# A change to a kernel

A Trainium2 kernel in raw Bass. Each change is traced through the code before it is run; then its result is given, and at the end why.

## The inputs

From the reference program:

~~~python
kernel_name = 'mk_audio_tower_d1_tok_audfeat256_r4_011a84'
~~~

The reference program's inputs, by name, type and shape:

~~~text
x: float32 [8, 375, 64]
L0_tok_l_in_w: float32 [192, 64]
L0_tok_l_in_b: float32 [192]
L0_tok_l_out_w: float32 [64, 64]
L0_tok_l_out_b: float32 [64]
L0_tok_ln1_g: float32 [64]
L0_tok_ln1_b: float32 [64]
L0_tok_ff_w1: float32 [256, 64]
L0_tok_ff_b1: float32 [256]
L0_tok_ff_w2: float32 [64, 256]
L0_tok_ff_b2: float32 [64]
L0_tok_ln2_g: float32 [64]
L0_tok_ln2_b: float32 [64]
L0_tok_m_in_w: float32 [192, 64]
L0_tok_m_in_b: float32 [192]
L0_tok_m_out_w: float32 [64, 64]
L0_tok_m_out_b: float32 [64]
L0_attn_W_Q: float32 [64, 64]
L0_attn_W_K: float32 [64, 64]
L0_attn_W_V: float32 [64, 64]
L0_ffn_Wq_pk: float32 [64, 512]
L0_ffn_pk_keys: float32 [2, 64, 8, 32]
L0_ffn_Wq: float32 [64, 512]
L0_ffn_keys_table: float32 [32768, 64]
L0_ffn_values_table: float32 [32768, 64]
L0_ffn_Wo: float32 [512, 64]
~~~

## The kernel

This version passes the check below. Parts that the changes do not touch are left out, as marked.

~~~python
from contextlib import ExitStack
import concourse.bass as bass
from concourse import mybir
import numpy as np
ALU = mybir.AluOpType
ACT = mybir.ActivationFunctionType
AX = mybir.AxisListType
F32 = mybir.dt.float32
F32R = mybir.dt.float32r
F16 = mybir.dt.float16
BF16 = mybir.dt.bfloat16
B, L, D = 8, 375, 64
NPAIR = B // 2
KSIZE = 32
LOUT = L - KSIZE + 1
NF = L // 2 + 1
S = NF + 1
XCH = 3
XROWS = L // XCH
H = 8
DH = D // H
QT = ((0, 95), (95, 94))
EPS = 1e-5
TT = ((0, 128), (128, 128), (256, 88))
NT = len(TT)
DFF = 4 * D
NKEY = 64
# ... lines 28 to 34 left out
CONST = {}
# ... lines 36 to 51 left out
def audio_tower(nc, consts, xrows, xcols, weights, biases, pkw, wq, wo, tables, out):
    with ExitStack() as ctx:
        def sb(name, shape, dt=F32):
            return ctx.enter_context(nc.sbuf_tensor(name, shape, dt))
        ps = ctx.enter_context(nc.psum_tensor("ps", [128, 8, 512], F32))
        hT = sb("hT", [128, NPAIR, LOUT])
        cst = sb("cst", [128, NCONST])
        x2T = sb("x2T", [128, NPAIR, LOUT])
        def const(name):
            return cst[:, CONST[name][0]:CONST[name][1]]
        def weight(name):
            return wts[:, WT[name][0]:WT[name][1]]
        def bias(name):
            return bia[:, BIAS[name]:BIAS[name] + 1]
# ... lines 66 to 72 left out
def token_mixer(nc, ps, hT, const, weight, bias, epst, cst, wts, bia, consts, xrows, xcols, weights, biases,
                pkw, wf, sel, eyeb, causb):
    with ExitStack() as ctx:
        def sb(name, shape, dt=F32):
            return ctx.enter_context(nc.sbuf_tensor(name, shape, dt))
        def sem(name):
            return ctx.enter_context(nc.semaphore(name))
        pkw_sb = sb("pkw_sb", [DKEY, 2, H, 128])
        s_load, wf_zeroed, wf_mm, wf_ready, cast_done = sem("s_load"), sem("wf_zeroed"), sem("wf_mm"), sem("wf_ready"), sem("cast_done")
        xr = sb("xr", [XROWS, XCH, B * D])
# ... lines 83 to 85 left out
        src = sb("src", [128, NPAIR, S])
        qT = sb("qT", [128, NPAIR, S])
        kT = sb("kT", [128, NPAIR, S])
# ... lines 89 to 100 stand in the diff
        cen = sb("cen", [128, NPAIR, S])
        sqr = sb("sqr", [128, NPAIR, S])
        rstd = sb("rstd", [128, NPAIR, S])
        hff = sb("hff", [128, 2, 2, NPAIR * S])
        q2 = sb("q2", [128, NPAIR])
        q2z = sb("q2z", [128, NPAIR, 32])
        s2 = sb("s2", [128, S])
# ... lines 108 to 115 left out
        win = sb("win", [128, 2, NPAIR, L])
        s_const, s_dft, s_sel, s_x, s_xT, s_w = sem("s_const"), sem("s_dft"), sem("s_sel"), sem("s_x"), sem("s_xT"), sem("s_w")
# ... lines 118 to 126 stand in the diff
        ff1_mm, relu_done, ff2_mm = sem("ff1_mm"), sem("relu_done"), sem("ff2_mm")
        kv2_mm, q2_mm, kv2_ready, q2_ready, q2z_ready = sem("kv2_mm"), sem("q2_mm"), sem("kv2_ready"), sem("q2_ready"), sem("q2z_ready")
        s2_mm, soft2, p2_mm, p2T_ready, o2_mm, om_done, o2_ready, tau_mm = (
# ... lines 130 to 136 stand in the diff
        with nc.Block() as block:
            @block.sync
            def _(sp_):
                for count, n in AHEAD.items():
# ... lines 141 to 151 left out
                sp_.wait_ge(s_load, 16)
            @block.gpsimd
# ... lines 154 to 191 stand in the diff
                nc.gpsimd.tensor_copy(eyeb[:, :], const("eye")).then_inc(cast_done, 1)
                nc.gpsimd.tensor_copy(causb[:, :], const("causal")).then_inc(cast_done, 1)
            @block.tensor
            def _(pe):
                def layer_norm(k, x, ready, n_ready, n):
                    for g in range(2):
                        pe.wait_ge(ready, n_ready + g)
                        nc.tensor.matmul(ps[:, g, 0:2 * S], const("mean"), x[:, two[g], :], start=True, stop=True).then_inc(mean_mm, 1)
# ... lines 200 to 213 left out
                for g in range(2):
                    nc.tensor.matmul(ps[:, 4 + g, 0:2 * S], weight("q1"), src[:, two[g], :], start=True, stop=True).then_inc(qk_mm, 1)
                for g in range(2):
                    nc.tensor.matmul(ps[:, 6 + g, 0:2 * S], weight("k1"), src[:, two[g], :], start=True, stop=True).then_inc(qk_mm, 1)
                for kt, (k0, kn) in enumerate(QT):
                    for p in range(NPAIR):
# ... lines 220 to 254 stand in the diff
                scores(0, 0)
                scores(0, 1)
                with pe.Fori(0, NPAIR // 2) as pp:
                    for par in range(2):
                        p = pp * 2 + par
                        for t in range(8):
                            pe.wait_ge(exp_done, 8 * p + t + 1)
                            if t == 6:
                                pe.wait_ge(qz_ready, 2 * p + 4)
                                pe.wait_ge(kp_ready, p + 2)
                            if t < 6:
# ... lines 266 to 290 stand in the diff
                            nc.tensor.matmul(ps[:, bank, 0:2 * S], weight("f1")[64 * b2:64 * b2 + 64, 128 * hf:128 * hf + 128],
                                             x1[64 * b2:64 * b2 + 64, two[g], :], start=True, stop=True).then_inc(ff1_mm, 1)
                for g in range(2):
                    for b2 in range(2):
                        pe.wait_ge(relu_done, 8)
                        for hf in range(2):
                            mm = nc.tensor.matmul(ps[64 * b2:64 * b2 + 64, 4 + g, 0:2 * S], weight("f2")[:, 64 * hf:64 * hf + 64],
                                                  hff[:, b2, hf, 2 * S * g:2 * S * (g + 1)], start=(hf == 0), stop=(hf == 1))
# ... lines 299 to 317 left out
                    mm = nc.tensor.transpose(ps[0:kn, 2 + kt, 0:128], s2[:, k0:k0 + kn], const("eye"))
# ... lines 319 to 334 left out
            def _(act):
# ... lines 336 to 349 left out
                nc.scalar.activation(src[:, :, 1:S], amp[:, :, :], ACT.Sqrt).then_inc(amp_done, 1)
                nc.scalar.preload_act_table_set("natural_log_exp_and_others")
                act.wait_ge(s_w, 32)
                for g in range(2):
                    act.wait_ge(qk_mm, g + 1)
                    nc.scalar.activation(qT[:, two[g], :], bank2(4 + g), ACT.Identity, bias=bias("bq1")).then_inc(q_ready, 1)
# ... lines 356 to 394 stand in the diff
                for g in range(2):
                    act.wait_ge(kv2_mm, g + 1)
                    nc.scalar.activation(kT[:, two[g], :], bank2(4 + g), ACT.Identity, bias=bias("bk2")).then_inc(kv2_ready, 1)
                act.wait_ge(kv2_mm, 4)
                for kt in range(2):
                    nc.scalar.activation(vt[0:QT[kt][1], kt, :], ps[0:QT[kt][1], kt, :], ACT.Copy).then_inc(kv2_ready, 1)
                act.wait_ge(soft2, 2)
                nc.scalar.activation(s2[:, :], ps[:, 7, 0:S], ACT.Exp, bias=m2[:, 1:2], scale=DH ** -0.5,
                                     accum_out=z2[:, 0:1]).then_inc(soft2, 1)
# ... lines 404 to 414 left out
            def _(dve):
# ... lines 416 to 432 left out
                for p in range(NPAIR):
                    dve.wait_ge(sq_done, p + 1)
                    V.tensor_tensor(amp[:, p, :], sq[:, p, 0:NF], sq[:, p, NF:2 * NF], ALU.add).then_inc(power_done, 1)
# ... lines 436 to 438 left out
                V.tensor_tensor(src[:, :, :], src[:, :, :], const("pe")[:, None, :].to_broadcast([128, NPAIR, S]), ALU.add).then_inc(src_done, 1)
                dve.wait_ge(s_w, 32)
# ... lines 441 to 458 stand in the diff
                row_max(0, 0)
                row_max(1, 1)
                with dve.Fori(0, NPAIR // 2) as pp:
                    for par in range(2):
                        p = pp * 2 + par
                        def copy_turned(t):
# ... lines 465 to 482 stand in the diff
                    V.scalar_tensor_tensor(x1[:, two[g], :], bank2(4 + g), bias("fb2"), x1[:, two[g], :], ALU.add, ALU.add).then_inc(res_done, 1)
                layer_norm(1, bias("g2"), bias("b2"))
                dve.wait_ge(q2_mm, 1)
                V.tensor_scalar(q2[:, :], ps[:, 6, 0:NPAIR], bias("bq2"), None, ALU.add).then_inc(q2_ready, 1)
                dve.wait_ge(q2_ready, 1)
                dve.wait_ge(zero_done, 3)
                V.tensor_tensor(q2z[:, :, 0:2 * H], q2[:, :, None].to_broadcast([128, NPAIR, 2 * H]),
# ... lines 490 to 543 left out
def retention_and_keys(nc, ps, hT, x2T, epst, cst, const, weight, wf, sel, eyeb, causb, wq, wo, tables, out):
    with ExitStack() as ctx:
        def sb(name, shape, dt=F32):
            return ctx.enter_context(nc.sbuf_tensor("k_" + name, shape, dt))
        def sem(name):
            return ctx.enter_context(nc.semaphore("k_" + name))
        NDC = NCH // 2
        WINDOW = (0, 2, 3, 1)
        STEPS = 6 + 6 + 6 + 1 + 3 + 3 + 3
        SPLIT = (1, 3)
        SPLITS = [d for d in range(NDC) if d % 4 in SPLIT]
        NSPLIT = len(SPLITS)
        NPART = 2 * NSPLIT // 8
# ... lines 557 to 559 left out
        MID0, MID1 = 6, 7
# ... lines 561 to 566 left out
        xs = sb("xs", [128, LOUT])
        sS = sb("sS", [128, NT, 2, NKEY])
# ... lines 569 to 591 left out
        P = cst[:, CONST["cos"][0]:CONST["decay"][1]].rearrange("p (t s) -> p t s", t=NT)
        nmax = sb("nmax", [128, NT])
        zz = sb("zz", [128, NT])
        rz = sb("rz", [128, NT])
        PT = cst[:, CONST["sel"][0]:CONST["sel"][0] + NT * LOUT].rearrange("p (t s) -> p t s", t=NT)
        def pairs_of(t):
            return t.rearrange("p r k s -> p (r k) s")
        cen, sqr, rstd, rcos = [pairs_of(W[:, 2 * k:2 * k + 2, :, :]) for k in range(4)]
        raw = W[:, 0:4, :, :].rearrange("p (w r) k s -> p w (r k) s", w=2)
# ... lines 601 to 607 stand in the diff
        high_done, low_done = sem("high_done"), sem("low_done")
        s_wo, s_out, passed = sem("s_wo"), sem("s_out"), sem("passed")
        zeroed, bank_zeroed, y_mm0, y_ready0 = sem("zeroed"), sem("bank_zeroed"), sem("y_mm0"), sem("y_ready0")
        mean_mm, cen_done, sqr_done, var_mm, log_done, rlog_done, ln_done = (
            sem("r_mean_mm"), sem("r_cen"), sem("r_sqr"), sem("r_var_mm"), sem("r_log"), sem("r_rstd"), sem("r_ln"))
        raw_mm, raw_ready, rot_mm, cos_done, sin_done, rot_ready = (
            sem("r_raw_mm"), sem("r_raw_ready"), sem("r_rot_mm"), sem("r_cos"), sem("r_sin"), sem("r_rot"))
        v_mm, v_ready, score_mm, dec_ready, ret_mm, ret_done = (
            sem("r_v_mm"), sem("r_v_ready"), sem("r_score_mm"), sem("r_dec"), sem("r_ret_mm"), sem("r_ret"))
        xs_ready, sim_mm, sim_ready, top_step, cand_step, mx_ready, floor_step, thr_step, rel_ready, ecs_ready, z_step, z_done, rz_z, gain_ready = (
# ... lines 618 to 625 left out
        s_mm, nmax_done, p_done, rz_ready, pn_ready, pt_mm, pt_ready, pt1_ready = (
# ... lines 627 to 629 left out
        AHEAD = {q_mm: 1, gain_ready: 1, main_done: 8, y_done: 1}
# ... lines 631 to 640 left out
        def part_of(t, slot, pair, half):
            if isinstance(pair, int):
                at = (2 * pair + half) * NPART
                return t[:, slot, at:at + NPART, :]
            return t[:, slot, bass.ds(pair * (2 * NPART) + half * NPART, NPART), :]
        def rows_of(slot, pair, half):
            first = FIRST_ROW[half]
            if isinstance(pair, int):
                return tab[:, slot, 8 * pair + first:8 * pair + first + NPART, :]
# ... lines 650 to 655 stand in the diff
                    body.head(hh, slot)
                    with eng.Fori(0, NPAIR) as pair:
# ... lines 658 to 661 left out
        with nc.Block() as block:
            @block.sync
            def _(sync):
# ... lines 665 to 681 left out
                def turn_scores(n, par):
                    wait_alone(sync, low_step, n + 1)
                    for odd, done in ((0, x_even), (1, x_odd)):
                        for t, (t0, m) in enumerate(TT):
                            rows = -(-m // 16) * 16
# ... lines 687 to 712 left out
            def _(pe):
                mm_, tr_ = nc.tensor.matmul, nc.tensor.transpose
                eye = const("eye")
                for p in range(NPAIR):
                    nc.tensor.matmul(ps[:, p, 0:LOUT], const("mean"), hT[:, p, :], start=True, stop=True).then_inc(mean_mm, 1)
                for p in range(NPAIR):
                    pe.wait_ge(sqr_done, p + 1)
                    nc.tensor.matmul(ps[:, 4 + p, 0:LOUT], const("mean"), sqr[:, p, :], start=True, stop=True).then_inc(var_mm, 1)
                def second_mean(p):
                    pe.wait_ge(ret_done, p + 1)
                    if p == 0:
                        pe.wait_ge(sin_done, 2 * NPAIR)
# ... lines 725 to 731 stand in the diff
                    for p in range(NPAIR):
                        pe.wait_ge(ln_done, p + 1)
                        if w == 1:
                            pe.wait_ge(log_done, NPAIR)
                        nc.tensor.matmul(ps[:, 4 * w + p, 0:LOUT], weight(("rq", "rk")[w]), x2T[:, p, :],
# ... lines 737 to 748 left out
                def retention_scores(p):
# ... lines 750 to 753 left out
                    for t, (t0, n) in enumerate(TT):
                        if p > 0 and t < 2:
                            pe.wait_ge(dec_ready, 2 * NT * (p - 1) + (2, 6)[t])
                        for b2 in range(2):
                            rows = slice(64 * b2, 64 * b2 + 64)
# ... lines 759 to 762 left out
                def mix(p):
                    if p >= 2:
                        pe.wait_ge(ret_done, p - 1)
                    for t, (t0, n) in enumerate(TT):
                        pe.wait_ge(dec_ready, 2 * NT * p + 2 * t + 2)
                        for b2 in range(2):
                            mm = nc.tensor.matmul(ps[64 * b2:64 * b2 + 64, 6 + p % 2, t0:LOUT],
                                                  rv[0:n, t, 128 * p + 64 * b2:128 * p + 64 * b2 + 64],
                                                  dec[p % 2][0:n, b2, DCOL[t]:DCOL[t] + LOUT - t0], start=(t == 0), stop=(t == NT - 1))
                    mm.then_inc(ret_mm, 1)
                retention_scores(0)
# ... lines 774 to 786 stand in the diff
                        wait_alone(pe, xs_ready, g * 16 + 16)
# ... lines 788 to 794 stand in the diff
                        c = 2 * d + k
                        mm = mm_(ps[:, 2 * (d % 2) + k, 0:LOUT], sel[:, (c // 8) % 2, c % 8, :], X[:, par, c // 8, 0:LOUT], start=True, stop=True)
                    mm.then_inc(log_mm, 1)
                def table_sum(i, slot, par, d):
                    sums = ps[:, 4 + par, 0:LOUT]
                    if d not in SPLITS:
                        at = 8 * WINDOW[d // 4] + 2 * (d % 4)
# ... lines 802 to 805 left out
                    else:
                        q = split_at(d)
                        at = 2 * (WINDOW[d // 4] * len(SPLIT) + SPLIT.index(d % 4))
# ... lines 809 to 834 left out
                def attention_scores(i, pj, pairs):
# ... lines 836 to 843 left out
                    for t, (t0, m) in enumerate(TT):
                        keys = t0 + m
                        bank, c0 = score_area(t, pj)
# ... lines 847 to 849 left out
                def turn_probabilities(i, pj):
                    pe.wait_ge(p_done, i * 3 + 3)
                    for kt, (k0, kn) in enumerate(TT):
                        bank, c0 = ((MID1, 0), (4 + pj, 0), (MID1, LOUT))[kt]
                        for t, (t0, m) in enumerate(TT):
                            if t >= kt:
                                mm = tr_(ps[0:kn, bank, c0 + t0 - k0:c0 + t0 - k0 + m], P[0:m, t, k0:k0 + kn], eye[0:m, 0:m])
                    mm.then_inc(pt_mm, 1)
                def attention_output(i):
                    pe.wait_ge(pt_ready, i + 1)
                    pe.wait_ge(pt1_ready, i + 1)
                    for t, (t0, m) in enumerate(TT):
                        for kt, (k0, kn) in enumerate(TT[:t + 1]):
                            mm = mm_(ps[0:m, MID1, 64 * t:64 * t + 64], PT[0:kn, kt, t0 - k0:t0 - k0 + m], vw[0:kn, kt, :],
# ... lines 864 to 881 stand in the diff
                    if d >= 2:
                        pe.wait_ge(w_done, d - 1)
# ... lines 884 to 889 stand in the diff
                    @staticmethod
                    def head(hh, slot):
# ... lines 892 to 929 left out
            def _(act):
                A = nc.scalar.activation
                def squares(k, p):
                    act.wait_ge(cen_done, NPAIR * k + p + 1)
                    A(sqr[:, p, :], cen[:, p, :], ACT.Square).then_inc(sqr_done, 1)
                def logarithm(k, p):
                    act.wait_ge(var_mm, NPAIR * k + p + 1)
                    A(rstd[:, p, :], ps[:, 5 if k else 4 + p, 0:LOUT], ACT.Ln, bias=epst[:, :]).then_inc(log_done, 1)
                def deviation(k, p):
                    act.wait_ge(log_done, NPAIR * k + p + 1)
                    A(rstd[:, p, :], rstd[:, p, :], ACT.Exp, scale=-0.5).then_inc(rlog_done, 1)
# ... lines 941 to 946 left out
                for w in range(2):
                    for p in range(NPAIR):
                        act.wait_ge(raw_mm, NPAIR * w + p + 1)
                        A(raw[:, w, p, :], ps[:, 4 * w + p, 0:LOUT], ACT.Copy).then_inc(raw_ready, 1)
                for t, (t0, n) in enumerate(TT):
                    act.wait_ge(v_mm, t + 1)
                    A(rv[0:n, t, :], ps[0:n, t, :], ACT.Copy).then_inc(v_ready, 1)
                def copy_similarities(n):
# ... lines 955 to 962 stand in the diff
                    act.wait_ge(thr_step, n * 2 + 2)
                    A(small[:, EDT, :], small[:, DT, :], ACT.Exp).then_inc(ecs_ready, 1)
                def high_part(n):
                    act.wait_ge(clamped, n * 2 + 2)
                    if not isinstance(n, int):
                        act.wait_ge(x_even, n * 48)
                        act.wait_ge(x_odd, n * 48)
                    A(spl[:, :, :, 0, :], aS[:, :, :, :], ACT.Copy).then_inc(high_ready, 1)
# ... lines 971 to 978 left out
                def table_high(slot, loads, pair, half):
                    act.wait_ge(s_tab[slot], loads * 48)
                    o, rows = part_of(tab_high, slot, pair, half), rows_of(slot, pair, half)
# ... lines 982 to 992 left out
                def probabilities(i, pj, t):
                    act.wait_ge(nmax_done, i * 3 + 3)
                    m, (bank, c0) = TT[t][1], score_area(t, pj)
                    A(P[0:m, t, 0:TT[t][0] + m], ps[0:m, bank, c0:c0 + TT[t][0] + m], ACT.Exp, bias=nmax[0:m, t:t + 1],
                      accum_out=zz[0:m, t:t + 1]).then_inc(p_done, 1)
                def copy_turned_probabilities(i):
                    act.wait_ge(pt_mm, i + 1)
                    A(PT[:, 0, :], ps[:, MID1, 0:LOUT], ACT.Copy)
                    A(PT[0:88, 2, 0:88], ps[0:88, MID1, LOUT:LOUT + 88], ACT.Copy).then_inc(pt_ready, 1)
                for pair in range(NPAIR):
                    for half in range(2):
                        table_high(0, 1, pair, half)
# ... lines 1005 to 1024 stand in the diff
                    exponentials(0, d)
# ... lines 1026 to 1192 left out
            def _(dve):
# ... lines 1194 to 1198 left out
                def centred(k, p):
                    dve.wait_ge(mean_mm, NPAIR * k + p + 1)
                    V.tensor_tensor(cen[:, p, :], hT[:, p, :], ps[:, 4 if k else p, 0:LOUT], ALU.subtract).then_inc(cen_done, 1)
                def normed(k, p):
                    dve.wait_ge(rlog_done, NPAIR * k + p + 1)
                    V.tensor_tensor(x2T[:, p, :], cen[:, p, :], rstd[:, p, :], ALU.mult).then_inc(ln_done, 1)
# ... lines 1205 to 1215 left out
                def decay(p):
                    if p >= 2:
                        dve.wait_ge(ret_mm, p - 1)
                    for t, (t0, n) in enumerate(TT):
                        for b2 in range(2):
                            dve.wait_ge(score_mm, 4 * p + (b2 + 1 if t == 0 else 4))
                            V.tensor_tensor(dec[p % 2][0:n, b2, DCOL[t]:DCOL[t] + LOUT - t0],
                                            ps[0:n, 2 * b2 + SBANK[t], SCOL[t]:SCOL[t] + LOUT - t0],
                                            const("decay")[0:n, 0:LOUT - t0], ALU.mult).then_inc(dec_ready, 1)
                def add(p):
                    dve.wait_ge(ret_mm, p + 1)
                    V.tensor_tensor(hT[:, p, :], hT[:, p, :], ps[:, 6 + p % 2, 0:LOUT], ALU.add).then_inc(ret_done, 1)
                decay(0)
                decay(1)
                add(0)
# ... lines 1231 to 1241 stand in the diff
                    else:
                        wait_alone(dve, sim_ready, n + 1)
                    for t, (t0, m) in enumerate(TT):
                        for p in range(2):
                            o = top[0:m, t, p, 8:16] if second else top[0:m, t, p, 0:8]
                            V.max(o, (rp if second else sS)[0:m, t, p, :]).then_inc(top_step, 1)
# ... lines 1248 to 1255 left out
                def sums_max(n, second):
                    if second:
                        wait_alone(dve, top_step, n * STEPS + 25)
                    else:
                        wait_alone(dve, cand_step, n * 2 + 2)
                    for t in range(NT):
                        o = fin[:, t, 8:16] if second else fin[:, t, 0:8]
                        V.max(o, (rc if second else cand)[:, t, :]).then_inc(top_step, 1)
                def sums_drop(n):
                    wait_alone(dve, top_step, n * STEPS + 22)
                    for t in range(NT):
                        V.match_replace(rc[:, t, :], fin[:, t, 0:8], cand[:, t, :], NEG).then_inc(top_step, 1)
                def threshold(n):
                    dve.wait_ge(top_step, n * STEPS + STEPS)
                    dve.wait_ge(floor_step, n * 2 + 2)
                    for t in range(NT):
                        o = V.tensor_scalar(small[:, MX, t:t + 1], fin[:, t, 15:16], small[:, AM, t:t + 1], small[:, FLOOR, t:t + 1],
                                            ALU.add, ALU.max)
                    o.then_inc(mx_ready, 1)
# ... lines 1275 to 1291 left out
                def row_max(i, pj):
                    dve.wait_ge(s_mm, i + 1)
                    for t, (t0, m) in enumerate(TT):
                        bank, c0 = score_area(t, pj)
# ... lines 1296 to 1309 left out
                def chosen(n):
                    dve.wait_ge(mx_ready, n + 1)
                    for t in range(NT):
                        o = V.tensor_scalar(rc[:, t, :], cand[:, t, :], small[:, MX, t:t + 1], None, ALU.is_ge)
                    o.then_inc(z_step, 1)
                def halves(n):
                    halves_max(n, False)
                    halves_drop(n, 0)
                    halves_drop(n, 1)
# ... lines 1319 to 1334 stand in the diff
                    weights(0, d)
                halves(1)
# ... lines 1337 to 1440 left out
    blocks = {
        "q1": _pair(li[:D].T), "k1": _pair(li[D:2 * D].T), "v1": _pair(li[2 * D:].T), "o1": _pair(t["l_out_w"].T),
        "q2": _pair(mi[:D].T), "k2": _pair(mi[D:2 * D].T), "v2": _pair(mi[2 * D:].T), "o2": _pair(t["m_out_w"].T),
        "f1": _twice(t["ff_w1"].T), "f2": t["ff_w2"].T.reshape(2, 128, D).transpose(1, 0, 2).reshape(128, 2 * D),
        "rq": _pair(np.asarray(i["L0_attn_W_Q"])), "rk": _pair(np.asarray(i["L0_attn_W_K"])),
        "rv": _pair(np.asarray(i["L0_attn_W_V"])),
# ... lines 1447 to 1476 left out
~~~

## The check

Each version is built for the chip and then run in the instruction-level simulator with its race detector on. The run must end, and the outputs must be finite and agree with the reference within bounds. A version can fail by a data race, a semaphore race, a deadlock, NaN or inf, wrong values, a read of memory that it has not written, or a refusal by the build. The simulator fills memory that was never written with NaN and refuses most reads of bytes that still belong to an earlier tile.

## Change 1, to the kernel above

~~~diff
--- before.py
+++ after.py
@@ -89,12 +89,13 @@
         vt = sb("vt", [95, 2, NPAIR * 128])
         qz = sb("qz", [128, 2, 2, H, S])
         kp = sb("kp", [128, 2, S])
-        vz = sb("vz", [95, 2, 2, H * (128 + DH)])
+        vz = sb("vz", [95, 2, 2, 2, 2, 4 * (64 + DH)])
         negmax = sb("negmax", [95, 2, 4])
-        ebias = sb("ebias", [95, 2, 4])
-        P = sb("P", [95, 4, 4, S])
-        Z = sb("Z", [95, 4, 4])
-        rz = sb("rz", [95, 4, 4])
+        bo = sb("bo", [128, 1])
+        heads = sb("heads", [128, 2 * H])
+        P = sb("P", [95, 2, 4, S])
+        oz = sb("oz", [128, 2, 2, 95])
+        rz = sb("rz", [128, 2, 95])
         PT = sb("PT", [95, 2, 2, 4 * 95])
         oT = sb("oT", [128, NPAIR, S])
         x1 = sb("x1", [128, NPAIR, S])
@@ -118,9 +119,11 @@
         dft_done, sq_done, power_done, amp_done = sem("dft_done"), sem("sq_done"), sem("power_done"), sem("amp_done")
         last_done, src_done = sem("last_done"), sem("src_done")
         qk_mm, v_mm, q_ready, k_ready, v_ready = sem("qk_mm"), sem("v_mm"), sem("q_ready"), sem("k_ready"), sem("v_ready")
-        qz_ready, score_done, max_done, ebias_done = sem("qz_ready"), sem("score_done"), sem("max_done"), sem("ebias_done")
+        qz_ready, score_done, max_done, bo_mm = sem("qz_ready"), sem("score_done"), sem("max_done"), sem("bo_mm")
+        oz_ready = sem("oz_ready")
+        heads_step = sem("heads_step")
         exp_done, ptr_done, pt0_ready, pt1_ready = sem("exp_done"), sem("ptr_done"), sem("pt0_ready"), sem("pt1_ready")
-        rz_ready, pn_ready, pv_done, oT_ready = sem("rz_ready"), sem("pn_ready"), sem("pv_done"), sem("oT_ready")
+        rz_ready, bo_ready, pv_done, oT_ready = sem("rz_ready"), sem("bo_ready"), sem("pv_done"), sem("oT_ready")
         proj_mm, res_done = sem("proj_mm"), sem("res_done")
         mean_mm, cen_done, sqr_done, var_mm, rstd_done, norm_done, ln_done = (
             sem("mean_mm"), sem("cen_done"), sem("sqr_done"), sem("var_mm"), sem("rstd_done"), sem("norm_done"), sem("ln_done"))
@@ -130,7 +133,7 @@
             sem("s2_mm"), sem("soft2"), sem("p2_mm"), sem("p2T_ready"), sem("o2_mm"), sem("om_done"), sem("o2_ready"), sem("tau_mm"))
         plus_done, tau_step, win_step, tsum_step, mix_done = sem("plus_done"), sem("tau_step"), sem("win_step"), sem("tsum_step"), sem("mix_done")
         zero_done, vz_zeroed, kp_ready, vz_ready, log_done = sem("zero_done"), sem("vz_zeroed"), sem("kp_ready"), sem("vz_ready"), sem("log_done")
-        AHEAD = {pt0_ready: 1, pt1_ready: 1, pv_done: 1, oT_ready: 2}
+        AHEAD = {pt0_ready: 1, pt1_ready: 1, pv_done: 1, oz_ready: 1, oT_ready: 2}
         two = [slice(0, 2), slice(2, 4)]
         def bank2(b, width=S):
             return ps[:, b, 0:2 * width].rearrange("p (a s) -> p a s", a=2)
@@ -154,38 +157,51 @@
             def _(pool):
                 pool.wait_ge(s_xT, 16)
                 nc.gpsimd.tensor_copy(src[:, :, 0:1], xT[:, :, L - 1:L]).then_inc(last_done, 1)
-                nc.gpsimd.memset(vz[:, :, :, :], 0.0).then_inc(vz_zeroed, 1)
+                nc.gpsimd.memset(vz[:, :, :, :, :, :], 0.0).then_inc(vz_zeroed, 1)
+                def head_blocks(rows, par, kt, hf):
+                    return vz[0:rows, par, kt, :, hf, :].rearrange("p b (j x) -> p b j x", j=4)
+                pool.wait_ge(vz_zeroed, 1)
+                for par in range(2):
+                    for kt in range(2):
+                        for hf in range(2):
+                            c0 = 32 - 32 * hf
+                            nc.gpsimd.memset(head_blocks(95, par, kt, hf)[:, :, :, c0:c0 + DH], 1.0).then_inc(vz_zeroed, 1)
                 def feed_keys(par, p):
                     k = kT[:, p, :] if isinstance(p, int) else kT[:, bass.ds(p, 1), :].rearrange("p a s -> p (a s)")
                     nc.gpsimd.tensor_copy(kp[:, par, :], k).then_inc(kp_ready, 1)
                 def feed_values(par, p):
                     for kt, (k0, kn) in enumerate(QT):
-                        blocks = vz[0:kn, par, kt, :].rearrange("p (h x) -> p h x", h=H)
-                        for b2 in range(2):
-                            c0 = 64 * b2
-                            v = vt[0:kn, kt, 128 * p + c0:128 * p + c0 + 64] if isinstance(p, int) else \
-                                vt[0:kn, kt, bass.ds(p * 128 + c0, 64)]
-                            nc.gpsimd.tensor_copy(blocks[:, :, c0:c0 + DH], v.rearrange("p (h d) -> p h d", h=H)).then_inc(vz_ready, 1)
+                        v = vt[0:kn, kt, 128 * p:128 * p + 128] if isinstance(p, int) else vt[0:kn, kt, bass.ds(p * 128, 128)]
+                        for hf in range(2):
+                            c0 = 32 * hf
+                            nc.gpsimd.tensor_copy(head_blocks(kn, par, kt, hf)[:, :, :, c0:c0 + DH],
+                                                  v.rearrange("p (b f j d) -> p b f j d", b=2, f=2, j=4)[:, :, hf]).then_inc(vz_ready, 1)
+                def divide_by_sums(p, qt):
+                    q0, m = QT[qt]
+                    o = oT[:, bass.ds(p, 1), q0:q0 + m].rearrange("p a s -> p (a s)")
+                    pool.wait_ge(rz_ready, 4 * p + (2 * qt + 2))
+                    pool.wait_ge(vz_ready, 4 * p + 8)
+                    for g in range(4):
+                        hf, at = g % 2, 32 * g
+                        a = nc.gpsimd.tensor_tensor(o[at:at + 32], oz[at:at + 32, qt, hf, 0:m], rz[at:at + 32, qt, 0:m], ALU.mult)
+                    a.then_inc(oT_ready, 1)
                 pool.wait_ge(k_ready, 2)
                 feed_keys(0, 0)
                 pool.wait_ge(v_ready, 1)
-                pool.wait_ge(vz_zeroed, 1)
+                pool.wait_ge(vz_zeroed, 9)
                 feed_values(0, 0)
                 with pool.Fori(0, NPAIR // 2) as pp:
                     for par in range(2):
                         p = pp * 2 + par
                         following = (p + 1) % NPAIR
-                        for t in range(8):
-                            n = QT[t // 4][1]
-                            pool.wait_ge(rz_ready, 8 * p + t + 1)
-                            nc.gpsimd.tensor_tensor(P[0:n, t % 4, :, :], P[0:n, t % 4, :, :],
-                                                    rz[0:n, t % 4, :, None].to_broadcast([n, 4, S]), ALU.mult).then_inc(pn_ready, 1)
-                            if t == 2:
-                                pool.wait_ge(score_done, 8 * p + 1)
-                                feed_keys(1 - par, following)
-                            if t == 4:
-                                pool.wait_ge(pv_done, 8 * p + 1)
-                                feed_values(1 - par, following)
+                        pool.wait_ge(score_done, 8 * p + 1)
+                        pool.wait_ge(oT_ready, 2 * p + 2)
+                        feed_keys(1 - par, following)
+                        pool.wait_ge(pv_done, 8 * p + 1)
+                        feed_values(1 - par, following)
+                        for qt in range(2):
+                            divide_by_sums(p, qt)
+                pool.wait_ge(oT_ready, 2 * NPAIR + 2)
                 pool.wait_ge(s_sel, 16)
                 pool.wait_ge(s_const, 16)
                 nc.gpsimd.tensor_copy(sel[:, :, :, :].rearrange("p w c m -> p (w c m)"), const("sel")).then_inc(cast_done, 1)
@@ -220,35 +236,37 @@
                         mm = nc.tensor.matmul(ps[0:kn, kt, 128 * p:128 * p + 128], src[:, p, k0:k0 + kn], weight("v1"),
                                               start=True, stop=True)
                     mm.then_inc(v_mm, 1)
+                nc.tensor.matmul(ps[:, 3, 400:401], weight("o1"), bias("bv1"), start=True, stop=True).then_inc(bo_mm, 1)
                 pe.wait_ge(v_ready, 1)
                 def scores(par, t):
-                    qt, b2, hf = t // 4, (t // 2) % 2, t % 2
+                    qt, j = t // 4, t % 4
                     q0, n = QT[qt]
-                    for j in range(4):
-                        mm = nc.tensor.matmul(ps[0:n, 2 * hf + j // 2, (j % 2) * S:(j % 2 + 1) * S],
-                                              qz[:, par, b2, 4 * hf + j, q0:q0 + n], kp[:, par, :], start=True, stop=True)
+                    for hf in range(2):
+                        for b2 in range(2):
+                            mm = nc.tensor.matmul(ps[0:n, 2 * (t % 2) + b2, hf * S:(hf + 1) * S],
+                                                  qz[:, par, b2, 4 * hf + j, q0:q0 + n], kp[:, par, :], start=True, stop=True)
                     mm.then_inc(score_done, 1)
                 def turn_probabilities(k, t):
-                    hf, n = t % 2, QT[t // 4][1]
-                    pe.wait_ge(pn_ready, k + 1)
+                    n = QT[t // 4][1]
                     pe.wait_ge(pt0_ready, k + 1)
                     pe.wait_ge(pt1_ready, k + 1)
-                    for j in range(4):
-                        for kt, (k0, kn) in enumerate(QT):
-                            mm = nc.tensor.transpose(ps[0:kn, 4 + kt, 95 * j:95 * j + n],
-                                                     P[0:n, t % 4, j, k0:k0 + kn], const("eye")[0:n, 0:n])
+                    for kt, (k0, kn) in enumerate(QT):
+                        for g in range(4):
+                            mm = nc.tensor.transpose(ps[0:kn, 4 + kt, 95 * g:95 * g + n],
+                                                     P[0:n, t % 2, g, k0:k0 + kn], const("eye")[0:n, 0:n])
                     mm.then_inc(ptr_done, 1)
                 def values(k, par, t):
-                    qt, b2, hf = t // 4, (t // 2) % 2, t % 2
+                    qt, j = t // 4, t % 4
                     n = QT[qt][1]
                     pe.wait_ge(pt0_ready, k + 2)
                     pe.wait_ge(pt1_ready, k + 2)
-                    for j in range(4):
-                        for kt, (k0, kn) in enumerate(QT):
-                            at = 128 * (4 * hf + j) + 64 * b2
-                            mm = nc.tensor.matmul(ps[64 * b2:64 * b2 + 64, 6 + qt, 0:n], vz[0:kn, par, kt, at:at + 64],
-                                                  PT[0:kn, hf, kt, 95 * j:95 * j + n],
-                                                  start=(hf == 0 and j == 0 and kt == 0), stop=(hf == 1 and j == 3 and kt == 1))
+                    for kt, (k0, kn) in enumerate(QT):
+                        for hf in range(2):
+                            for b2 in range(2):
+                                g = 2 * b2 + hf
+                                mm = nc.tensor.matmul(ps[64 * b2:64 * b2 + 64, 6 + hf, 0:n], vz[0:kn, par, kt, b2, hf, 64 * j:64 * j + 64],
+                                                      PT[0:kn, t % 2, kt, 95 * g:95 * g + n],
+                                                      start=(j == 0 and kt == 0), stop=(j == 3 and kt == 1))
                     mm.then_inc(pv_done, 1)
                 pe.wait_ge(qz_ready, 2)
                 pe.wait_ge(kp_ready, 1)
@@ -266,25 +284,22 @@
                                 scores(par, t + 2)
                             else:
                                 scores(1 - par, t - 6)
-                            if t >= 1:
-                                turn_probabilities(8 * p + (t - 1), t - 1)
+                            turn_probabilities(8 * p + t, t)
                             if t == 1:
                                 pe.wait_ge(vz_ready, 4 * p + 4)
-                            if t >= 2:
-                                if t in (2, 6):
-                                    pe.wait_ge(oT_ready, 2 * p + (t // 4 + 1))
-                                values(8 * p + (t - 2), par, t - 2)
-                        turn_probabilities(8 * p + 7, 7)
-                        values(8 * p + 6, par, 6)
+                            if t >= 1:
+                                if t in (1, 5):
+                                    pe.wait_ge(oz_ready, 2 * p + (t // 4 + 1))
+                                values(8 * p + (t - 1), par, t - 1)
                         values(8 * p + 7, par, 7)
                 pe.wait_ge(oT_ready, 2 * NPAIR + 2)
                 pe.wait_ge(exp_done, 8 * NPAIR + 2)
                 for g in range(2):
                     nc.tensor.matmul(ps[:, 4 + g, 0:2 * S], weight("o1"), oT[:, two[g], :], start=True, stop=True).then_inc(proj_mm, 1)
                 layer_norm(0, x1, res_done, 1, 2)
-                for b2 in range(2):
-                    for hf in range(2):
-                        for g in range(2):
+                for hf in range(2):
+                    for g in range(2):
+                        for b2 in range(2):
                             if b2 == 0 and hf == 0:
                                 pe.wait_ge(ln_done, g + 1)
                             bank = (4 * b2 + 2 * hf + g + 4) % 8
@@ -356,39 +371,42 @@
                 act.wait_ge(v_mm, 2)
                 nc.scalar.activation(vt[0:95, :, :], ps[0:95, 0:2, :], ACT.Copy).then_inc(v_ready, 1)
                 def exponentials(t):
-                    hf, n = t % 2, QT[t // 4][1]
-                    for j in range(4):
-                        a = nc.scalar.activation(P[0:n, t % 4, j, :], ps[0:n, 2 * hf + j // 2, (j % 2) * S:(j % 2 + 1) * S],
-                                                 ACT.Exp, bias=ebias[0:n, hf, j:j + 1], scale=DH ** -0.5,
-                                                 accum_out=Z[0:n, t % 4, j:j + 1])
+                    n = QT[t // 4][1]
+                    for b2 in range(2):
+                        for hf in range(2):
+                            g = 2 * b2 + hf
+                            a = nc.scalar.activation(P[0:n, t % 2, g, :], ps[0:n, 2 * (t % 2) + b2, hf * S:(hf + 1) * S],
+                                                     ACT.Exp, bias=negmax[0:n, t % 2, g:g + 1])
                     a.then_inc(exp_done, 1)
                 for t in range(2):
-                    act.wait_ge(ebias_done, t + 1)
+                    act.wait_ge(max_done, t + 1)
                     exponentials(t)
                 with act.Fori(0, NPAIR) as p:
                     def copy_turned(t):
                         act.wait_ge(ptr_done, 8 * p + t + 1)
                         nc.scalar.activation(PT[:, t % 2, 1, :], ps[0:95, 5, 0:380], ACT.Copy).then_inc(pt1_ready, 1)
-                    def copy_output(qt):
-                        q0, m = QT[qt]
-                        act.wait_ge(pv_done, 8 * p + (4 * qt + 4) + 1)
-                        nc.scalar.activation(oT[:, bass.ds(p, 1), q0:q0 + m].rearrange("p a s -> p (a s)"),
-                                             ps[:, 6 + qt, 0:m], ACT.Identity, bias=bias("bv1")).then_inc(oT_ready, 1)
+                    def invert_sums(qt):
+                        m = QT[qt][1]
+                        act.wait_ge(oz_ready, 2 * p + (qt + 2))
+                        for g in range(4):
+                            hf, at, sums = g % 2, 32 * g, 32 * (g + 1 - 2 * (g % 2))
+                            a = nc.scalar.activation(rz[at:at + 32, qt, 0:m], oz[sums:sums + 32, qt, hf, 0:m], ACT.Ln)
+                        a.then_inc(rz_ready, 1)
+                        act.wait_ge(rz_ready, 4 * p + (2 * qt + 1))
+                        nc.scalar.activation(rz[:, qt, 0:m], rz[:, qt, 0:m], ACT.Exp, scale=-1.0).then_inc(rz_ready, 1)
                     for t in range(8):
-                        if t >= 1:
-                            copy_turned(t - 1)
-                        act.wait_ge(ebias_done, 8 * p + t + 3)
+                        copy_turned(t)
+                        if t == 6:
+                            invert_sums(0)
+                        act.wait_ge(max_done, 8 * p + t + 3)
                         exponentials((t + 2) % 8)
-                        if t == 6:
-                            copy_output(0)
-                    copy_turned(7)
-                    copy_output(1)
+                    invert_sums(1)
                 act.wait_ge(zero_done, 2)
                 deviations(0)
                 for k in range(8):
-                    b2, hf, g = k // 4, (k // 2) % 2, k % 2
+                    hf, g, b2 = k // 4, (k // 2) % 2, k % 2
                     act.wait_ge(ff1_mm, k + 1)
-                    nc.scalar.activation(hff[:, b2, hf, 2 * S * g:2 * S * (g + 1)], ps[:, (k + 4) % 8, 0:2 * S], ACT.Relu,
+                    nc.scalar.activation(hff[:, b2, hf, 2 * S * g:2 * S * (g + 1)], ps[:, (4 * b2 + 2 * hf + g + 4) % 8, 0:2 * S], ACT.Relu,
                                          bias=bias(("fb1a", "fb1b")[hf])).then_inc(relu_done, 1)
                 deviations(1)
                 act.wait_ge(vz_ready, 4 * (NPAIR + 1))
@@ -441,18 +459,25 @@
                 for g in range(2):
                     dve.wait_ge(qk_mm, 3 + g)
                     V.tensor_scalar(kT[:, two[g], :], bank2(6 + g), bias("bk1"), None, ALU.add).then_inc(k_ready, 1)
+                dve.wait_ge(bo_mm, 1)
+                V.tensor_scalar(bo[:, :], ps[:, 3, 400:401], bias("bo1"), None, ALU.add).then_inc(bo_ready, 1)
                 def row_max(k, t):
-                    hf, n = t % 2, QT[t // 4][1]
+                    n = QT[t // 4][1]
                     dve.wait_ge(score_done, k + 1)
-                    V.tensor_reduce(negmax[0:n, hf, :].rearrange("p (b h) -> p b h", b=2),
-                                    ps[0:n, 2 * hf:2 * hf + 2, 0:2 * S].rearrange("p b (h k) -> p b h k", h=2),
+                    V.tensor_reduce(negmax[0:n, t % 2, :].rearrange("p (b h) -> p b h", b=2),
+                                    ps[0:n, 2 * (t % 2):2 * (t % 2) + 2, 0:2 * S].rearrange("p b (h k) -> p b h k", h=2),
                                     AX.X, ALU.max, negate=True).then_inc(max_done, 1)
-                    dve.wait_ge(max_done, k + 1)
-                    V.tensor_scalar(ebias[0:n, hf, :], negmax[0:n, hf, :], DH ** -0.5, None, ALU.mult).then_inc(ebias_done, 1)
                 def mask_queries(par, p, b2):
                     q = qT[:, p:p + 1, :] if isinstance(p, int) else qT[:, bass.ds(p, 1), :]
                     V.tensor_tensor(qz[:, par, b2, :, :], q.to_broadcast([128, H, S]),
-                                    const("batch_head")[:, H * b2:H * b2 + H, None].to_broadcast([128, H, S]), ALU.mult).then_inc(qz_ready, 1)
+                                    heads[:, H * b2:H * b2 + H, None].to_broadcast([128, H, S]), ALU.mult).then_inc(qz_ready, 1)
+                def take_outputs(p, qt):
+                    m = QT[qt][1]
+                    dve.wait_ge(pv_done, 8 * p + (4 * qt + 4) + 1)
+                    dve.wait_ge(oT_ready, 2 * p + (qt + 1))
+                    V.tensor_copy(oz[:, qt, :, 0:m], ps[:, 6:8, 0:m]).then_inc(oz_ready, 1)
+                V.tensor_scalar(heads[:, :], const("batch_head"), DH ** -0.5, None, ALU.mult).then_inc(heads_step, 1)
+                dve.wait_ge(heads_step, 1)
                 dve.wait_ge(q_ready, 2)
                 for b2 in range(2):
                     mask_queries(0, 0, b2)
@@ -465,18 +490,17 @@
                             dve.wait_ge(ptr_done, 8 * p + t + 1)
                             V.tensor_copy(PT[:, t % 2, 0, :], ps[0:95, 4, 0:380]).then_inc(pt0_ready, 1)
                         for t in range(8):
-                            n = QT[t // 4][1]
-                            dve.wait_ge(exp_done, 8 * p + t + 1)
-                            V.reciprocal(rz[0:n, t % 4, :], Z[0:n, t % 4, :]).then_inc(rz_ready, 1)
+                            if t == 5:
+                                take_outputs(p, 0)
                             row_max(8 * p + (t + 2), (t + 2) % 8)
-                            if t >= 1:
-                                copy_turned(t - 1)
+                            copy_turned(t)
                             if t in (1, 3):
                                 mask_queries(1 - par, (p + 1) % NPAIR, t // 2)
-                        copy_turned(7)
+                        take_outputs(p, 1)
+                dve.wait_ge(bo_ready, 1)
                 for g in range(2):
                     dve.wait_ge(proj_mm, g + 1)
-                    V.scalar_tensor_tensor(x1[:, two[g], :], bank2(4 + g), bias("bo1"), src[:, two[g], :], ALU.add, ALU.add).then_inc(res_done, 1)
+                    V.scalar_tensor_tensor(x1[:, two[g], :], bank2(4 + g), bo[:, :], src[:, two[g], :], ALU.add, ALU.add).then_inc(res_done, 1)
                 layer_norm(0, bias("g1"), bias("b1"))
                 for g in range(2):
                     dve.wait_ge(ff2_mm, 2 * g + 2)
@@ -601,7 +625,7 @@
         spare = tab[:, 1, :, :].rearrange("p c d -> p (c d)")
         rqk = spare[:, 0:2 * NPAIR * LOUT].rearrange("p (w a s) -> p w a s", w=2, a=NPAIR)
         rv = y[:, :, :, :].rearrange("p b t d -> p (b t d)").rearrange("p (t n) -> p t n", t=NT)
-        SBANK, SCOL, DCOL = (0, 1, 1), (0, 0, 216), (0, 344, 560)
+        SBANK, SCOL, DCOL, YBANK = (0, 1, 1), (0, 0, 216), (0, 344, 560), (4, 5, 7)
         dec = [t.rearrange("p (b n) -> p b n", b=2) for t in (spare[:, 2 * NPAIR * LOUT:2 * NPAIR * LOUT + 1296],
                                                               cst[:, CONST["sel"][0]:CONST["sel"][0] + 1296])]
         s_tab, tab_high_ready, tab_low_ready = [sem("s_tab0"), sem("s_tab1")], sem("tab_high_ready"), sem("tab_low_ready")
@@ -650,6 +674,8 @@
             return tab[:, slot, bass.ds(pair * 8 + first, NPART), :]
         def score_area(t, pj):
             return ((4 + pj, 0), (4 + pj, 128), (MID1, 0))[t]
+        def sim_bank(n):
+            return 5 if isinstance(n, int) and n == 0 else MID0
         def rounds(eng, body):
             with eng.Fori(0, H // 2) as hh:
                 for slot in range(2):
@@ -725,7 +751,9 @@
                     nc.tensor.matmul(ps[:, 4, 0:LOUT], const("mean"), hT[:, p, :], start=True, stop=True).then_inc(mean_mm, 1)
                 def second_variance(p):
                     pe.wait_ge(sqr_done, NPAIR + p + 1)
-                    if p > 0:
+                    if p == 1:
+                        pe.wait_ge(sim_ready, 1)
+                    if p > 1:
                         pe.wait_ge(log_done, NPAIR + p)
                     nc.tensor.matmul(ps[:, 5, 0:LOUT], const("mean"), sqr[:, p, :], start=True, stop=True).then_inc(var_mm, 1)
                 for w in range(2):
@@ -774,13 +802,11 @@
                 retention_scores(1)
                 mix(0)
                 retention_scores(2)
+                second_mean(0)
                 mix(1)
-                second_mean(0)
+                second_variance(0)
                 retention_scores(3)
-                second_variance(0)
                 mix(2)
-                second_mean(1)
-                mix(3)
                 def similarities(n, par, head, g=None):
                     if g is not None:
                         pe.wait_ge(sim_ready, n)
@@ -788,7 +814,7 @@
                     for t, (t0, m) in enumerate(TT):
                         rhs = wf[:, par, head, :, :] if isinstance(head, int) else \
                             wf[:, par, bass.ds(head, 1), :, :].rearrange("p a b k -> p (a b) k")
-                        mm = mm_(ps[0:m, MID0, 128 * t:128 * t + 128], (x2T[:, 0, :] if g is None else xs)[:, t0:t0 + m], rhs, start=True, stop=True)
+                        mm = mm_(ps[0:m, sim_bank(n), 128 * t:128 * t + 128], (x2T[:, 0, :] if g is None else xs)[:, t0:t0 + m], rhs, start=True, stop=True)
                     mm.then_inc(sim_mm, 1)
                 def log_weights(i, par, d):
                     for k in range(2):
@@ -864,18 +890,17 @@
                                      start=(kt == 0), stop=(kt == t))
                     mm.then_inc(y_mm, 1)
                 pe.wait_ge(ln_done, NPAIR + 1)
-                pe.wait_ge(ret_done, 3)
                 similarities(0, 0, 0)
-                second_variance(1)
-                for p in range(2, NPAIR):
+                mix(3)
+                for p in range(1, NPAIR):
                     second_mean(p)
                     second_variance(p)
+                pe.wait_ge(log_done, 2 * NPAIR)
                 for t, (t0, m) in enumerate(TT):
                     for p in range(NPAIR):
-                        mm = tr_(ps[0:m, t, 128 * p:128 * p + 128], hT[:, p, t0:t0 + m], eye)
+                        mm = tr_(ps[0:m, YBANK[t], 128 * p:128 * p + 128], hT[:, p, t0:t0 + m], eye)
                     mm.then_inc(y_mm0, 1)
                 pe.wait_ge(zeroed, 9)
-                pe.wait_ge(y_ready0, NT)
                 similarities(1, 1, 0)
                 pe.wait_ge(x_even, 48)
                 for d in range(LEAD):
@@ -884,6 +909,7 @@
                     if d == 4:
                         pe.wait_ge(x_odd, 48)
                     log_weights(0, 0, d)
+                pe.wait_ge(y_ready0, NT)
                 pe.wait_ge(bank_zeroed, 1)
                 pe.wait_ge(s_wo, 16)
                 class Body:
@@ -955,8 +981,8 @@
                     act.wait_ge(sim_mm, n + 1)
                     if not isinstance(n, int) or n > 0:
                         act.wait_ge(a_ready, n * 2)
-                    A(sS[:, 0:2, :, :], ps[:, MID0, 0:256], ACT.Copy)
-                    A(sS[0:88, 2, :, :], ps[0:88, MID0, 256:384], ACT.Copy).then_inc(sim_ready, 1)
+                    A(sS[:, 0:2, :, :], ps[:, sim_bank(n), 0:256], ACT.Copy)
+                    A(sS[0:88, 2, :, :], ps[0:88, sim_bank(n), 256:384], ACT.Copy).then_inc(sim_ready, 1)
                 def candidate_weights(n):
                     act.wait_ge(rel_ready, n + 1)
                     A(ecs[:, :, :], ecs[:, :, :], ACT.Exp)
@@ -1005,20 +1031,22 @@
                 squares(1, 0)
                 logarithm(1, 0)
                 deviation(1, 0)
-                squares(1, 1)
                 act.wait_ge(zeroed, 9)
                 copy_similarities(0)
+                squares(1, 1)
                 logarithm(1, 1)
                 deviation(1, 1)
-                for p in range(2, NPAIR):
-                    squares(1, p)
-                    logarithm(1, p)
-                    deviation(1, p)
+                squares(1, 2)
+                high_part(0)
+                candidate_weights(0)
+                logarithm(1, 2)
+                deviation(1, 2)
+                squares(1, 3)
+                logarithm(1, 3)
+                deviation(1, 3)
                 for t, (t0, m) in enumerate(TT):
                     act.wait_ge(y_mm0, t + 1)
-                    A(y[0:m, :, t, :], ps[0:m, t, :].rearrange("p (b d) -> p b d", b=B), ACT.Copy).then_inc(y_ready0, 1)
-                candidate_weights(0)
-                high_part(0)
+                    A(y[0:m, :, t, :], ps[0:m, YBANK[t], :].rearrange("p (b d) -> p b d", b=B), ACT.Copy).then_inc(y_ready0, 1)
                 copy_similarities(1)
                 act.wait_ge(ln_done, 2 * NPAIR)
                 for d in range(LEAD):
@@ -1231,11 +1259,9 @@
                 centred(1, 0)
                 decay(2)
                 add(1)
+                normed(1, 0)
                 decay(3)
-                normed(1, 0)
-                centred(1, 1)
                 add(2)
-                add(3)
                 def halves_max(n, second):
                     if second:
                         wait_alone(dve, top_step, n * STEPS + 12)
@@ -1319,16 +1345,19 @@
                     halves_max(n, True)
                     largest_score(n)
                 halves(0)
+                add(3)
+                centred(1, 1)
+                sums_max(0, False)
+                sums_drop(0)
+                sums_max(0, True)
+                threshold(0)
                 normed(1, 1)
                 centred(1, 2)
-                sums_max(0, False)
-                sums_drop(0)
+                chosen(0)
                 normed(1, 2)
                 centred(1, 3)
-                sums_max(0, True)
-                threshold(0)
-                chosen(0)
                 normed(1, 3)
+                dve.wait_ge(y_ready0, NT)
                 V.memset(ps[:, 5, :], 0.0).then_inc(bank_zeroed, 1)
                 softmax_sum(0)
                 for d in range(LEAD - 1):
~~~

### Trace

1. Hunks in order.
- Buffers: `vz` becomes `[95,2,2,2,2,288]`; `ebias` and `Z` go; `bo`, `heads`, `oz` are added; `P` and `rz` are reshaped.
- Semaphores: `bo_mm`, `bo_ready`, `oz_ready`, `heads_step` come; `ebias_done` and `pn_ready` go; `AHEAD` gains `oz_ready: 1`.
- Pool: ones in `vz`, new `feed_values`, `divide_by_sums`.
- PE: `bo` matmul in bank 3, score banks by `t % 2`, values in banks 6+hf, FF1 loop order.
- ACT: bias from `negmax`, `invert_sums`, Relu order.
- DVE: `heads`, `take_outputs`, reciprocal removed.
- Retention: `YBANK`, `sim_bank`, new orders on PE, ACT and DVE, and a wait on `y_ready0` before the bank 5 memset.

2. Layout of `vz`. A head block is 72 wide and the window is `64 * j:64 * j + 64`. Block j lands at relative column 8j + c0. Values at c0 = 32hf give row 32hf+8j, which is head 4hf+j. Ones at 32-32hf fill the other half. Does a neighbour intrude? Block j-1 ends at 8j-64+c0, at most -8; block j+1 starts at 72 or more. So bank 6+hf holds values in one 32-row half and sums in the other. `sums` for g=0..3 is 32, 0, 96, 64, with hf=g%2: these match.

3. Pool start. One memset gives `vz_zeroed` 1, a wait follows, and eight ones-memsets give 9; `pool.wait_ge(vz_zeroed, 9)` precedes `feed_values`. The source view `[:, :, hf]` is [kn,2,4,8], equal to the destination. The 6-index zero memset covers a wholly contiguous tensor, so it reduces to one run; whether the builder merges it is not printed.

4. Bias. `ps[:, 3, 400:401]` takes o1ᵀ·bv1, and `bo` adds bo1, replacing bv1 inside `oT`; the algebra agrees. Does a score write collide with the DVE read of bank 3? `scores(0, 1)` follows `pe.wait_ge(qz_ready, 2)`, raised by DVE instructions after that read in a FIFO queue. `bo_ready` guards the later use as a scalar. PE's wait for `s_w` lies in left-out lines.

5. Softmax scale. `heads` carries `DH ** -0.5` into `qz`, so `Exp` with bias `negmax` and scale 1 is right. `heads_step` orders the same-engine read. S=189, so two heads take 378 columns of a bank. Index g=2*b2+hf agrees in `row_max`, `P`, the transposes and `PT`.

6. The removed `exp_done` wait on DVE: can `row_max(8p+t+2)` overwrite `negmax[t%2]` while exp t reads it? It waits `score_done` k+1, and PE issued those scores after `exp_done >= 8p+t+1`. That transitive chain covers it. ACT waits `max_done` 8p+t+3, which is row_max 8p+t+2.

7. `P` has two slots. ACT writes slot t%2 for t+2 after `copy_turned(t)` waited `ptr_done` 8p+t+1, so transpose t has read it. `PT[t%2]` is rewritten at t after transpose t, which PE issues after values(t-2). TensorE completes matmuls in program order, as the Trainium skill's TensorE page says.

8. Banks 6 and 7 across qt. `oz_ready` starts at 1. At t=1, p=0 PE waits 1; at t=5 it waits 2p+2, which is `take_outputs(p,0)`. At p=1, t=1 the need is 3: both copies of p=0. DVE at t=5 waits `pv_done` 8p+5 (1 ahead plus values 0..3 of this p); values(3) is issued in PE's t=4 trip, needing copies only through t=3. At the end the wait is 8p+9, met by values(7). No cycle there. First-flag: j=0, kt=0 starts each bank and each 64-row half once, separately.

9. `oz` and `rz` reuse. `take_outputs(p,qt)` waits `oT_ready` 2p+qt+1; with 2 ahead this is divide(p-1,qt). ACT Ln for p follows `oz_ready` 2p+qt+2, so `rz` is also free. `rz_ready` goes 4p+1, 4p+2, 4p+3, 4p+4; the self-wait 4p+2qt+1 and Pool's 4p+2qt+2 match. Each 32-partition operand starts on a quadrant, and Pool's two inputs share partitions. Pool touches only SBUF.

10. Pool loop. At p it waits `score_done` 8p+1 (scores of p-1 finished with `kp[1-par]`), its own `oT_ready` 2p+2, then `pv_done` 8p+1. PE needs `kp_ready` p+2 at t=6. Could divide(p-1,1) hold this up? ACT's `invert_sums(1)` needs values(7) of p-1, which needs only copies already made. PE's t=0 of p uses `exp_done` 8p+1, issued earlier. On the last trip `oT_ready` reaches 10, as PE and Pool wait. `vz_ready` totals 20, ACT's wait.

11. FF1 order is now banks 4,0,5,1,6,2,7,3; ACT uses the same formula with k = 4hf+2g+b2. Banks 4 and 0 are written after `ln_done` 1, and bank 0 holds g=0's mean; the others follow `ln_done` 2. The second FF layer still waits for eight Relus.

12. Retention on PE and DVE. `second_mean(0)` waits add(0), which needs mix(0), issued. `normed(1,0)` needs variance(0), which needs centred(1,0), before decay(2): reachable. scores(3) needs decay(2), reachable. `similarities(0)` writes bank 5 after `ln_done` 5, so variance(0) has been read. `second_variance(1)` waits `sim_ready` 1, then p=2 and 3 wait `log_done` 6 and 7. `halves(0)` needs only that copy; mix(3) needs add(1) and decay(3). Bank 4 reuse: mean(p) follows variance(p-1), which waited `sqr_done`, so centred(p-1) is over.

13. `YBANK` (4,5,7): `log_done` 8 frees 4 and 5; `ret_done` 4, waited in mean(3), frees 7. Writing `y` over `rv` follows mix(3) in PE order. `similarities(1)` uses bank 6, read last by add(2). The LEAD log weights use banks 0..3, so moving `pe.wait_ge(y_ready0, NT)` behind them touches nothing of 4, 5, 7. DVE's memset of bank 5 now waits `y_ready0`; the ACT copies before it need no later DVE work.

14. ACT order. squares(1,2) needs centred(1,2), after threshold(0). `candidate_weights(0)` needs `rel_ready` and `thr_step`; DVE's `chosen(0)` comes before normed(1,2), which waits for ACT's later deviation. `high_part(0)` precedes `candidate_weights(0)`. The Pool code behind `clamped`, `cand_step`, `rel_ready` and `floor_step` is left out. So are any aliases of `spl`, `rp` and `cand`; add(3) precedes `high_part(0)`.

15. Weighing. No printed line leaves a count off or a buffer unguarded. SBUF falls, since `P` loses 6048 bytes against about 3.3 KiB of growth. The riskiest new access is the reuse of banks 6 and 7 for both qt, closed by `pe.wait_ge(oz_ready, 2 * p + (t // 4 + 1))`. Remaining doubt rests on the left-out aliases and Pool waits, and on the 6-index memset. The forecast is a pass.

Verdict before the run: it passes the check (chance of passing: 80 in 100).

### Result

The version passed the check. It also gave the right result on a Trainium2 chip.

## Why change 1 passed

A near version failed with a data race:

~~~text
RaceCondition: Serialization hazard (Pool instruction with Q7 core 0 reading SBUF partitions 32-47 then Pool instruction with Q7 core 2 reading SBUF partitions 32-47): the earlier instruction is Pool instruction #71 and engine Pool is only synchronized with Pool instructions through #65 when the current instruction issues; two Q7 cores both reading, or both writing, the same 16 SBUF partitions at the same time can corrupt data and hang the Pool engine (seen on trn2 hardware). Make the Pool engine wait for the earlier instruction's completion before it issues the current one.
Earlier instruction:
[cut]
~~~

From that version to this one:

~~~diff
--- before.py
+++ after.py
@@ -202,4 +202,5 @@
                         for qt in range(2):
                             divide_by_sums(p, qt)
+                pool.wait_ge(oT_ready, 2 * NPAIR + 2)
                 pool.wait_ge(s_sel, 16)
                 pool.wait_ge(s_const, 16)
~~~

The easiest place to break it was Pool against Pool. `divide_by_sums` starts its operands at `32 * g`, while the feeds and the later casts start at partition 0. Q7 cores are counted from the start partition, so for g=1 core 0 reads partitions 32-47; in an instruction starting at 0, core 2 reads them. The rule in the message: Pool must wait for the first instruction's completion before the second issues.

Inside the loop, `pool.wait_ge(vz_ready, 4 * p + 8)` puts the feeds before the divides. `pool.wait_ge(oT_ready, 2 * p + 2)` puts the divides of p-1 before the next `feed_keys`. After the loop, `pool.wait_ge(oT_ready, 2 * NPAIR + 2)` asks for 10: 2 ahead plus two divides for each of four pairs. The `sel` cast follows.

The near version lacks only that last line. Its waits on `s_sel` and `s_const` say nothing about Pool. The message puts #71 as reader by core 0 and Pool as synchronized only through #65. Likely #65 is the last `feed_values` copy and #71 the g=1 multiply of qt=1 (six instructions later), with the `sel` cast as the second reader. The result reports a correct run on a Trainium2 chip.

The trace in hindsight. The forecast was reached without the deciding check, though. Step 10 counts `oT_ready` to 10 "as PE and Pool wait", and step 9 checks quadrant starts, yet no step asks which Q7 core reads which partitions, so the line that matters is counted but not seen as a guard. Step 15 ranks banks 6 and 7 as the riskiest access; the near run shows a fault on Pool instead.

The result settles the open doubts on the 6-index memset and on the build. Step 14 rested in part on left-out Pool lines and aliases. That add(3) precedes `high_part(0)` is printed, though: ACT runs `squares(1, 2)` first, which waits for `centred(1, 2)`, and DVE issues that after `add(3)`.

To carry over. When a change adds Pool instructions whose operands start at partitions other than 0, check them against every Pool instruction that, with another start, also reads (or also writes) the same 16 partitions: Pool must wait for the earlier one's completion before the later one issues, including in the code after the loop.
